# A change to a kernel

A Trainium2 kernel in raw Bass. Each change is traced through the code before it is run; then its result is given, and at the end why.

## The inputs

From the reference program:

~~~python
kernel_name = 'mk_vit_tower_cls_d1_tok_img768_r4_c7cd54'
~~~

The reference program's inputs, by name, type and shape:

~~~text
x: float32 [64, 3, 96, 96]
cls_tok: float32 [1, 1, 192]
L0_tok_W: float32 [192, 768]
L0_tok_b: float32 [192]
L0_tok_pos_embed: float32 [1, 36, 192]
L0_attn_w_q: float32 [8, 192, 96]
L0_attn_w_k: float32 [8, 192, 96]
L0_attn_w_v: float32 [8, 192, 96]
L0_attn_w_o: float32 [8, 96, 192]
L0_attn_rel_emb: float32 [8, 199, 96, 1]
L0_ffn_g1: float32 [192]
L0_ffn_b1: float32 [192]
L0_ffn_g2: float32 [192]
L0_ffn_b2: float32 [192]
L0_ffn_Wr: float32 [192]
L0_ffn_br: float32 []
L0_ffn_Wq: float32 [192, 192]
L0_ffn_bq: float32 [192]
L0_ffn_Wk: float32 [192, 192]
L0_ffn_bk: float32 [192]
L0_ffn_Wv: float32 [192, 192]
L0_ffn_bv: float32 [192]
L0_ffn_Wo: float32 [192, 192]
L0_ffn_bo: float32 [192]
L0_ffn_Wm: float32 [192, 192]
L0_ffn_bm: float32 [192]
L0_ffn_W1: float32 [192, 768]
L0_ffn_bf1: float32 [768]
L0_ffn_W2: float32 [768, 192]
L0_ffn_bf2: float32 [192]
~~~

## The kernel

This version passes the check below. Parts that the changes do not touch are left out, as marked.

~~~python
from contextlib import ExitStack
import concourse.bass as bass
from concourse import mybir
F32 = mybir.dt.float32
ALU = mybir.AluOpType
ACT = mybir.ActivationFunctionType
AX_X = mybir.AxisListType.X
BATCH, CHANNELS, SIDE, PATCH = 64, 3, 96, 16
HP = SIDE // PATCH
NP = HP * HP
TOK = NP + 1
E = 192
EC = E // 2
GB = 3
GT = GB * TOK
G = 2
RB = G * GB
RT = G * GT
RUNS = -(-BATCH // RB)
LAST_B = BATCH - (RUNS - 1) * RB
PD = CHANNELS * PATCH * PATCH
PC = PD // 128
H1, D1 = 8, 96
QUAD = 4
UNITS = (H1 // QUAD) * G
QCH = QUAD * D1 // 128
CHUNKS = (H1 // QUAD) * QCH
TAIL = 128 - D1
assert TAIL * QCH == D1
H2, D2 = 12, 16
HC = EC // D2
SEL = 6
GS = GB * SEL
RS = G * GS
FF = 768
FC = FF // 128
MAX_DIST = 100
REL = 2 * TOK - 1
EPS = 1e-5
NEG = -1e30
XP = CHANNELS * RB * HP
TW = HP // 2
CONST = {}
_at = 0
for _name, _n in (("ident", 128), ("same", GT), ("lower", GT), ("apart", GB), ("slot", GS),
                  ("headmask", HC), ("apart2", GT), ("shift", REL)):
    CONST[_name] = (_at, _at + _n)
    _at += _n
CONST_COLS = _at
class Signal:
    def __init__(self, sem, per_run, early):
        self.sem, self.per_run, self.early = sem, per_run, early
    def at(self, run, k=None):
        return (run + self.early) * self.per_run + (self.per_run if k is None else k)
    def before(self, run):
        assert self.early
        return run * self.per_run + self.per_run
def vit_block(nc, a):
    with ExitStack() as ctx:
        def sb(name, shape):
            return ctx.enter_context(nc.sbuf_tensor(name, shape, F32))
        def bank(name):
            return ctx.enter_context(nc.psum_tensor(name, [128, 512], F32))
        def sem(name):
            return ctx.enter_context(nc.semaphore(name))
        def signal(name, per_run=1, early=0):
            return Signal(sem(name), per_run, early)
        const = sb("const", [128, CONST_COLS])
        def cst(name, p=128):
            lo, hi = CONST[name]
            return const[0:p, lo:hi]
        ident = cst("ident")
        w_raw = sb("w_raw", [EC, 2, PD])
        w_tok = sb("w_tok", [128, PC, E])
        pos_tok = sb("pos_tok", [GT, E])
        b_tok = sb("b_tok", [GT, E])
        w_q = sb("w_q", [EC, 2, CHUNKS, 128])
        w_k = sb("w_k", [EC, 2, CHUNKS, 128])
        w_v = sb("w_v", [EC, 2, H1 * D1])
        w_o = sb("w_o", [128, FC, E])
        rel = sb("rel", [REL, H1, D1])
        place = sb("place", [REL, TOK, GT])
        rel_sum = sb("rel_sum", [REL, H1])
        pos_bias = sb("pos_bias", [GT, H1, GT])
        cols = sb("cols", [EC, 8, 2])
        g1, b1, g2, b2, bq, bk, bv, wr = (cols[:, n, :] for n in range(8))
        vec_rows = sb("vec_rows", [8, E])
        b_ff1_rows = sb("b_ff1_rows", [FC, 128])
        wr_all = sb("wr_all", [EC, 2, GT])
        br_neg = sb("br_neg", [GT, 1])
# ... lines 91 to 104 left out
        x_t = sb("x_t", [128, PC, RT])
# ... lines 106 to 139 left out
        sel = sb("sel", [GT, G, RS])
# ... lines 141 to 149 left out
        mix_t = sb("mix_t", [EC + 1, 2, RT])
# ... lines 151 to 164 left out
        ctx2_t = sb("ctx2_t", [EC + 1, 2, RS])
# ... lines 166 to 178 left out
        bank_proj = [bank("bank_proj0"), bank("bank_proj1")]
        bank_score = bank("bank_score")
        bank_turn = bank("bank_turn")
        bank_pv = bank("bank_pv")
        bank_front = bank("bank_front")
        bank_back = [bank("bank_back0"), bank("bank_back1")]
        ld_tok, ld_attn, ld_back = sem("ld_tok"), sem("ld_attn"), sem("ld_back")
        zeroed = sem("zeroed")
        wt_turned, wt_copied = sem("wt_turned"), sem("wt_copied")
        pos_ready = sem("pos_ready")
        rel_summed, rel_placed, bias_ready = sem("rel_summed"), sem("rel_placed"), sem("bias_ready")
        vector_passed, pool_passed = sem("vector_passed"), sem("pool_passed")
        place_ready = sem("place_ready")
        cols_turned, cols_ready = sem("cols_turned"), sem("cols_ready")
        wr_ready, power_ready = sem("wr_ready"), sem("power_ready")
        x_loaded = sem("x_loaded")
# ... lines 195 to 241 left out
        def cols_of(g):
            return slice(g * GT, (g + 1) * GT)
        def half(k):
            return slice(k * EC, (k + 1) * EC)
        def exists(run):
            return type(run) is not int or 0 <= run < RUNS
        UNIT = [(quad, g) for quad in range(H1 // QUAD) for g in range(G)]
        block = ctx.enter_context(nc.Block())
        @block.sync
        def _(sp):
            sp.sem_inc(y_stored.sem, y_stored.per_run)
            def load_x(first, images):
                for c in range(CHANNELS):
                    sp.dma_start(
                        x_rows[c * RB * HP:c * RB * HP + images * HP].rearrange("p a w b -> p (a w b)"),
                        a["x"][bass.ds(first, images), c].rearrange("b (r q) w -> b r (q w)", q=PATCH),
                    ).then_inc(x_loaded, 16)
            def store(run, first, images):
                sp.wait_ge(y_ready.sem, y_ready.at(run))
                out = a["out"].rearrange("b t e -> (b t) e")
                for g in range(-(-images // GB)):
                    n = min(GB, images - g * GB) * TOK
                    sp.dma_start(out[bass.ds(first * TOK + g * GT, n)], y[0:n, g]).then_inc(y_stored.sem, 16)
            load_x(0, RB)
            sp.dma_start(const[:], a["consts"]).then_inc(ld_tok, 16)
            sp.dma_start(w_raw[:], a["L0_tok_W"].rearrange("(k e) d -> e k d", e=EC)).then_inc(ld_tok, 16)
            sp.wait_ge(zeroed, 2)
            for b in range(GB):
                rows = slice(b * TOK + 1, (b + 1) * TOK)
                sp.dma_start(pos_tok[rows], a["L0_tok_pos_embed"][0]).then_inc(ld_tok, 16)
                sp.dma_start(pos_tok[b * TOK:b * TOK + 1], a["cls_tok"][0]).then_inc(ld_tok, 16)
                sp.dma_start(b_tok[rows], a["L0_tok_b"].rearrange("(o e) -> o e", o=1).broadcast_to([NP, E])).then_inc(ld_tok, 16)
            src = a["L0_attn_w_v"].rearrange("h (k e) d -> k e h d", e=EC)
            for k in range(2):
                sp.dma_start(w_v[:, k].rearrange("p (h d) -> p h d", h=H1), src[k]).then_inc(ld_attn, 16)
            for w, name in ((w_q, "w_q"), (w_k, "w_k")):
                for k in range(2):
                    for quad in range(H1 // QUAD):
                        dst = w[:, k, quad * QCH:(quad + 1) * QCH]
                        heads = a["L0_attn_" + name][quad * QUAD:(quad + 1) * QUAD, half(k)]
                        sp.dma_start(dst[:, :, 0:D1], heads[0:QCH].rearrange("h e d -> e h d")).then_inc(ld_attn, 16)
                        sp.dma_start(dst[:, :, D1:128], heads[QCH].rearrange("e (n t) -> e n t", t=TAIL)).then_inc(ld_attn, 16)
            for w, name in ((w_q2, "Wq"), (w_k2, "Wk"), (w_v2, "Wv"), (w_o2, "Wo"), (w_m, "Wm"), (w_ff1, "W1")):
                sp.dma_start(w[0:EC], a["L0_ffn_" + name].rearrange("(k e) d -> e k d", e=EC)).then_inc(ld_back, 16)
            sp.dma_start(w_ff2[:], a["L0_ffn_W2"].rearrange("(k e) d -> e k d", e=128)).then_inc(ld_back, 16)
            def reload_x(run, images):
                sp.wait_ge(x_split_done.sem, x_split_done.at(run - 1))
                load_x(run * RB, images)
            reload_x(1, RB)
            reload_x(2, RB)
            with sp.Fori(0, RUNS - 4) as i:
                reload_x(i + 3, RB)
                store(i, i * RB, RB)
            reload_x(RUNS - 1, LAST_B)
            for run in range(RUNS - 4, RUNS):
                store(run, run * RB, RB if run < RUNS - 1 else LAST_B)
            sp.wait_ge(y_stored.sem, y_stored.at(RUNS - 1))
        @block.gpsimd
        def _(pool):
            pool.memset(power[:], -0.5).then_inc(power_ready, 1)
            pool.memset(power2[:], -0.5).then_inc(power_ready, 1)
            pool.memset(zero[:], 0.0).then_inc(power_ready, 1)
            pool.wait_ge(power_ready, 3)
            def keep_h(run):
                pool.wait_ge(h_ready.sem, h_ready.at(run))
                pool.tensor_tensor(h_keep[:], h[:], zero[:], ALU.add).then_inc(h_kept.sem, 1)
            def ln1(run):
                pool.wait_ge(ve1_done.sem, ve1_done.at(run))
                pool.tensor_tensor(rstd1[:], ve1[:], power[:], ALU.pow).then_inc(rstd1_done.sem, 1)
            def shift(run, u):
                pool.wait_ge(rowmax_done.sem, rowmax_done.at(run, u + 1))
                if u >= 2:
                    pool.wait_ge(probs_ready.sem, probs_ready.at(run, u - 1))
                pool.tensor_tensor(shifted[:, u % 2], logits[:, u % 2],
                                   rowmax[:, u % 2].unsqueeze(2).broadcast_to([GT, QUAD, GT]),
                                   ALU.subtract).then_inc(shifted_done.sem, 1)
            def ln2(run):
                pool.wait_ge(ve2_done.sem, ve2_done.at(run))
                pool.tensor_tensor(rstd2[:], ve2[:], power2[:], ALU.pow).then_inc(rstd2_done.sem, 1)
            def outer_residual(run):
                pool.tensor_tensor(h2_b[:], h2[:], b_ff2[:].unsqueeze(1).broadcast_to([GT, G, E]),
                                   ALU.add).then_inc(h2b_ready.sem, 1)
            def weigh(run):
                pool.wait_ge(n2t_ready.sem, n2t_ready.at(run))
                pool.wait_ge(score_step.sem, score_step.at(run))
                pool.tensor_tensor(weighted[:], n2_t[:],
                                   score[0:EC].unsqueeze(1).broadcast_to([EC, 2, RT]),
                                   ALU.mult).then_inc(weighted_done.sem, 1)
            def mix(run):
                pool.wait_ge(pool_step.sem, pool_step.at(run))
                pool.tensor_tensor(spread[:].rearrange("p k (b t) -> p k b t", t=TOK),
                                   pooled_n[:].unsqueeze(3).broadcast_to([EC, 2, RB, TOK]),
                                   score[0:EC].rearrange("p (b t) -> p b t", t=TOK).unsqueeze(1).broadcast_to([EC, 2, RB, TOK]),
                                   ALU.mult).then_inc(mix_step.sem, 1)
                pool.wait_ge(mix_step.sem, mix_step.at(run, 1))
                pool.tensor_tensor(mix_t[0:EC], spread[:], n2_t[:], ALU.add).then_inc(mix_step.sem, 1)
            def norm2(run):
                pool.wait_ge(den2_done.sem, den2_done.at(run))
                pool.wait_ge(exp2_done.sem, exp2_done.at(run))
                pool.tensor_tensor(probs2[:], exp2[:], den2_inv[:].unsqueeze(2).broadcast_to([HC * GS, 4, GT]),
                                   ALU.mult).then_inc(probs2_ready.sem, 1)
            def ln3(run):
                pool.wait_ge(ve3_done.sem, ve3_done.at(run))
                pool.tensor_tensor(rstd3[:], ve3[:], power[:], ALU.pow).then_inc(rstd3_done.sem, 1)
            def add_h3(run):
                pool.wait_ge(h3_ready.sem, h3_ready.at(run))
                pool.wait_ge(h2b_ready.sem, h2b_ready.at(run))
                pool.tensor_tensor(h3_b[:], h3[:], h2_b[:], ALU.add).then_inc(h3b_ready.sem, 1)
            def body(i):
                back, front, ahead = i, i + 1, i + 2
                b, f, a = exists(back), exists(front), exists(ahead)
                if b:
                    weigh(back)
                    mix(back)
                if f:
                    keep_h(front)
                if b:
                    outer_residual(back)
                if f:
                    shift(front, 0)
                if b:
                    norm2(back)
                if f:
                    shift(front, 1)
                    shift(front, 2)
                if b:
                    ln3(back)
                if f:
                    shift(front, 3)
                if a:
                    ln1(ahead)
                if b:
                    add_h3(back)
                if f:
                    ln2(front)
            body(-2)
            pool.wait_ge(ld_back, LD_BACK)
            body(-1)
            with pool.Fori(0, RUNS - 2) as i:
# ... lines 381 to 384 left out
        def _(act):
            act.sem_inc(qk_copied.sem, qk_copied.per_run)
            act.sem_inc(ctx1_copied.sem, ctx1_copied.per_run)
            act.dma_start(w_o[:], a["L0_attn_w_o"].rearrange("h d e -> (h d) e").rearrange("(k p) e -> p k e", p=128)).then_inc(ld_attn, 16)
            act.dma_start(rel[:], a["L0_attn_rel_emb"][:, MAX_DIST - TOK:MAX_DIST - TOK + REL].rearrange("h r d o -> r h (d o)")).then_inc(ld_attn, 16)
            for n, name in enumerate(("g1", "b1", "g2", "b2", "bq", "bk", "bv", "Wr")):
                act.dma_start(vec_rows[n:n + 1], a["L0_ffn_" + name].rearrange("(o e) -> o e", o=1)).then_inc(ld_back, 16)
            act.dma_start(br_neg[:], a["L0_ffn_br"].rearrange("(o e) -> o e", o=1).broadcast_to([GT, 1])).then_inc(ld_back, 16)
            act.dma_start(b_ff1_rows[:], a["L0_ffn_bf1"].rearrange("(m p) -> m p", p=128)).then_inc(ld_back, 16)
            act.dma_start(b_ff2[:], a["L0_ffn_bf2"].rearrange("(o e) -> o e", o=1).broadcast_to([GT, E])).then_inc(ld_back, 16)
            act.dma_start(w_o2[EC:EC + 1, 1], a["L0_ffn_bo"].rearrange("(o e) -> o e", o=1)).then_inc(ld_back, 16)
            act.dma_start(w_m[EC:EC + 1, 1], a["L0_ffn_bm"].rearrange("(o e) -> o e", o=1)).then_inc(ld_back, 16)
            def copy_x(run, j):
                hf, tri = j // 2, j % 2
# ... lines 399 to 405 left out
            def copy_n1(run):
                act.wait_ge(n1_turned.sem, n1_turned.at(run))
                act.copy(n1_t[:].rearrange("p k t -> p (k t)"), bank_front[0:EC, 0:2 * RT]).then_inc(n1_copied.sem, 1)
            def copy_v(run, j):
                g, part = j // 2, j % 2
                act.wait_ge(v_done.sem, v_done.at(run, j + 1))
                act.copy(v[:, g, part * QUAD:(part + 1) * QUAD, 0:D1],
                         bank_proj[j % 2][0:GT, 0:QUAD * D1].rearrange("p (h d) -> p h d", h=QUAD)).then_inc(v_copied.sem, 1)
            def copy_qk(run, j):
                quad, n = j // QCH, j % QCH
                act.wait_ge(qk_done.sem, qk_done.at(run, j + 1))
                src = bank_proj[j % 2][:, 0:2 * RT].rearrange("p (a t) -> p a t", a=2)
                act.copy(qk[:, quad * QUAD + n], src[0:D1]).then_inc(qk_copied.sem, 1)
                act.copy(qk[n * TAIL:(n + 1) * TAIL, quad * QUAD + QCH], src[D1:128]).then_inc(qk_copied.sem, 1)
            def exp1(run, u):
                act.wait_ge(shifted_done.sem, shifted_done.at(run, u + 1))
                act.activation(probs[:, u % 2], shifted[:, u % 2], ACT.Exp).then_inc(probs_ready.sem, 1)
            def copy_probs(run, u):
                act.wait_ge(probs_turned.sem, probs_turned.at(run, u + 1))
                act.copy(probs_t[:, u % 2].rearrange("p h t -> p (h t)"), bank_turn[0:GT, 0:QUAD * GT]).then_inc(probs_copied.sem, 1)
            def copy_ctx1(run, u):
                quad, g = UNIT[u]
                act.wait_ge(ctx1_turned.sem, ctx1_turned.at(run, u + 1))
                act.copy(ctx1_t[:, 3 * quad:3 * quad + 3, cols_of(g)],
                         bank_turn[:, 0:3 * GT].rearrange("p (k t) -> p k t", k=3)).then_inc(ctx1_copied.sem, 1)
            def exp_score(run):
                act.wait_ge(z_done.sem, z_done.at(run))
                act.activation(score_e[:], bank_back[0][0:GT, 0:RT], ACT.Exp, bias=br_neg[:], scale=-1.0).then_inc(score_exp.sem, 1)
            def copy_k2(run):
                act.wait_ge(k2_done.sem, k2_done.at(run))
                for k in range(2):
                    act.activation(k2_t[:, k], bank_back[1][0:EC, k * RT:(k + 1) * RT], ACT.Identity,
                                   bias=bk[:, k:k + 1]).then_inc(k2_copied.sem, 1)
            def copy_v2(run):
                act.wait_ge(v2_done.sem, v2_done.at(run))
                act.copy(v2[:].rearrange("p g e -> p (g e)"), bank_back[0][0:GT, 0:G * E]).then_inc(v2_copied.sem, 1)
            def copy_q2(run):
                act.wait_ge(q2_done.sem, q2_done.at(run))
                for k in range(2):
                    act.activation(q2_t[:, k], bank_back[0][0:EC, k * RS:(k + 1) * RS], ACT.Identity,
                                   bias=bq[:, k:k + 1]).then_inc(q2_copied.sem, 1)
            def exp_2(run):
                act.wait_ge(max2_done.sem, max2_done.at(run))
                for j in range(4):
                    act.activation(exp2[:, j], logits2[:, j], ACT.Exp, bias=negmax2[:, j:j + 1],
                                   accum_out=den2[:, j:j + 1]).then_inc(exp2_done.sem, 1)
            def copy_p2(run):
                act.wait_ge(p2_turned.sem, p2_turned.at(run))
                act.copy(probs2_t[:].rearrange("p j t -> p (j t)"), bank_back[0][0:GT, 0:4 * HC * GS]).then_inc(p2_copied.sem, 1)
            def copy_attn2(run):
                act.wait_ge(ao_done.sem, ao_done.at(run))
                act.copy(attn2[:], bank_back[1][0:RS, 0:E]).then_inc(attn2_copied.sem, 1)
            def gelu(run, first):
                for m in range(first, first + 2):
                    if m % 2 == 0:
                        act.wait_ge(ff1_done.sem, ff1_done.at(run, m // 2 + 1))
                    act.activation(ff_t[:, m], bank_back[(m // 2 + 1) % 2][:, (m % 2) * RT:(m % 2 + 1) * RT], ACT.Gelu,
                                   bias=b_ff1[:, m:m + 1]).then_inc(gelu_done.sem, 1)
# ... lines 464 to 524 left out
                    copy_ctx1(front, 3)
                if b:
                    gelu(back, 4)
            act.wait_ge(zeroed, 6)
            body(-2)
            body(-1)
            with act.Fori(0, RUNS - 2) as i:
                body(i)
            body(RUNS - 2)
            body(RUNS - 1)
        @block.vector
        def _(dve):
            dve.memset(pos_tok[:], 0.0).then_inc(zeroed, 1)
            dve.memset(b_tok[:], 0.0).then_inc(zeroed, 1)
            dve.memset(x_t[:], 0.0).then_inc(zeroed, 1)
            dve.memset(sel[:], 0.0).then_inc(zeroed, 1)
            dve.memset(v[:, :, :, D1:D1 + 1], 1.0).then_inc(zeroed, 1)
            dve.memset(mix_t[EC:EC + 1], 1.0).then_inc(zeroed, 1)
            dve.memset(ctx2_t[EC:EC + 1], 1.0).then_inc(zeroed, 1)
            for s in (logits_ready, ctx1_ready, h2_ready, y_ready):
                dve.sem_inc(s.sem, s.per_run)
            for j in range(PC // 2):
                dve.wait_ge(wt_turned, j + 1)
                dve.tensor_copy(w_tok[:, 2 * j:2 * j + 2, :].rearrange("p c e -> p (c e)"),
                                bank_proj[j % 2][:, 0:2 * E]).then_inc(wt_copied, 1)
            dve.wait_ge(ld_tok, LD_TOK)
            dve.tensor_tensor(pos_tok[:], pos_tok[:], b_tok[:], ALU.add).then_inc(pos_ready, 1)
            shift_ap = cst("shift", REL)
            dve.tensor_copy(place[:].rearrange("p n (b q) -> p n b q", b=GB),
                            bass.AP(tensor=shift_ap.tensor, offset=shift_ap.offset,
                                    ap=[shift_ap.ap[0], [1, TOK], [0, GB], [1, TOK]])).then_inc(place_ready, 1)
            def stats(run, src, st, mv, s_st, s_mv):
                for g in range(G):
                    dve.bn_stats(st[:, g], src[:, g]).then_inc(s_st.sem, 1)
                for g in range(G):
                    dve.wait_ge(s_st.sem, s_st.at(run, g + 1))
                    dve.sem_inc(vector_passed, 1)
                    dve.bn_aggr(mv[:, g], st[:, g]).then_inc(s_mv.sem, 1)
            def standardise(dst, src, mv, rstd, done):
                for g in range(G):
                    dve.tensor_scalar(dst[:, g], src[:, g], mv[:, g, 0:1], rstd[:, g:g + 1],
                                      ALU.subtract, ALU.mult).then_inc(done.sem, 1)
            def with_eps(run, ve, mv, s_mv, done):
                dve.wait_ge(s_mv.sem, s_mv.at(run))
                dve.tensor_scalar(ve, mv[:, :, 1], EPS, None, ALU.add).then_inc(done.sem, 1)
            def ln2_stats(run):
                dve.wait_ge(h2_ready.sem, h2_ready.at(run))
                stats(run, h2, stats2, mv2, stats2_done, mv2_done)
                with_eps(run, ve2[:, 0], mv2, mv2_done, ve2_done)
                dve.tensor_scalar(ve2[:, 1], mv2[:, :, 1], 1.0 + EPS, EPS * EPS, ALU.mult, ALU.add).then_inc(ve2_done.sem, 1)
            def ln2_norm(run):
                dve.wait_ge(rstd2_done.sem, rstd2_done.at(run))
                standardise(nn2, h2, mv2, rstd2[:, 1], nn2_ready)
            def ln2_first(run):
                standardise(n2, h2, mv2, rstd2[:, 0], n2_ready)
            def add_pos(run):
                dve.wait_ge(tok_done.sem, tok_done.at(run))
                if type(run) is not int or run > 0:
                    dve.wait_ge(h_kept.sem, h_kept.at(run - 1))
                dve.tensor_tensor(h[:], bank_front[0:GT, 0:G * E].rearrange("p (g e) -> p g e", g=G),
                                  pos_tok[:].unsqueeze(1).broadcast_to([GT, G, E]), ALU.add).then_inc(h_ready.sem, 1)
            def ln1_stats(run):
                dve.wait_ge(h_ready.sem, h_ready.at(run))
                stats(run, h, stats1, mv1, stats1_done, mv1_done)
                with_eps(run, ve1[:], mv1, mv1_done, ve1_done)
            def ln1_norm(run):
                dve.wait_ge(rstd1_done.sem, rstd1_done.at(run))
                standardise(n1, h, mv1, rstd1, n1_ready)
            def gain(run, turned, src_bank, dst, gg, bb, done):
                dve.wait_ge(turned.sem, turned.at(run))
                for k in range(2):
                    dve.tensor_scalar(dst[:, k], src_bank[0:EC, k * RT:(k + 1) * RT], gg[:, k:k + 1], bb[:, k:k + 1],
                                      ALU.mult, ALU.add).then_inc(done.sem, 1)
            def route(run):
                dve.wait_ge(score_exp.sem, score_exp.at(run))
# ... lines 600 to 611 left out
                                             in1=cst("same", GT), op0=ALU.is_lt, op1=ALU.mult).then_inc(cmp_done.sem, 1)
                    dve.scalar_tensor_tensor(out=tied[:, g], in0=score[:, cols_of(g)], scalar=score_col[:, g:g + 1],
                                             in1=cst("lower", GT), op0=ALU.is_equal, op1=ALU.mult).then_inc(cmp_done.sem, 1)
# ... lines 615 to 625 left out
                    dve.tensor_scalar(sel[:, g, g * GS:(g + 1) * GS], cst("slot", GT), rank[:, g:g + 1], None,
                                      ALU.is_equal).then_inc(sel_ready.sem, 1)
# ... lines 628 to 637 left out
            def split_x(run):
                dve.wait_ge(x_loaded, (run + 1) * 16 * CHANNELS)
                if type(run) is not int or run > 0:
                    dve.wait_ge(x_turned.sem, x_turned.at(run - 1))
                dve.tensor_copy(x_split[:].rearrange("p w (a b) -> p w a b", b=PATCH),
                                x_rows[:].rearrange("p a w b -> p w a b")).then_inc(x_split_done.sem, 1)
# ... lines 644 to 665 left out
            def den_2(run):
                dve.wait_ge(exp2_done.sem, exp2_done.at(run))
                dve.reciprocal(den2_inv[:], den2[:]).then_inc(den2_done.sem, 1)
# ... lines 669 to 695 left out
            def ln2_gain(run):
                gain(run, n2_turned, bank_back[1], n2_t, g1, b1, n2t_ready)
            def residual1(run):
                dve.wait_ge(wo_done.sem, wo_done.at(run))
                dve.wait_ge(h_kept.sem, h_kept.at(run))
                dve.tensor_tensor(h2[:].rearrange("p g e -> p (g e)"), bank_front[0:GT, 0:G * E],
                                  h_keep[:].rearrange("p g e -> p (g e)"), ALU.add).then_inc(h2_ready.sem, 1)
            def merge(run):
                dve.wait_ge(n2_ready.sem, n2_ready.at(run))
                dve.wait_ge(mix_done.sem, mix_done.at(run))
                for g in range(G):
                    dve.scalar_tensor_tensor(out=mixed[:, g], in0=bank_back[0][0:GT, g * E:(g + 1) * E], scalar=unrouted[:, g:g + 1],
                                             in1=n2[:, g], op0=ALU.mult, op1=ALU.add).then_inc(mixed_done.sem, 1)
# ... lines 709 to 716 left out
            def ln3_norm(run):
                dve.wait_ge(rstd3_done.sem, rstd3_done.at(run))
                standardise(n3, h3, mv3, rstd3, n3_ready)
            def ln3_gain(run):
                gain(run, n3_turned, bank_back[0], n3_t, g2, b2, n3t_ready)
            def residual3(run):
                dve.wait_ge(ff2_done.sem, ff2_done.at(run))
                dve.wait_ge(h3b_ready.sem, h3b_ready.at(run))
                dve.wait_ge(y_stored.sem, y_stored.before(run))
                dve.tensor_tensor(y[:].rearrange("p g e -> p (g e)"), bank_back[0][0:GT, 0:G * E],
                                  h3_b[:].rearrange("p g e -> p (g e)"), ALU.add).then_inc(y_ready.sem, 1)
            def body(i):
                back, front, ahead = i, i + 1, i + 2
                b, f, a = exists(back), exists(front), exists(ahead)
                if a:
                    split_x(ahead)
                if b:
                    ln2_first(back)
                    route(back)
                    pool_scores(back)
                    copy_sel(back)
                    q2_by_head(back)
                if f:
                    softmax1(front, 0)
                if b:
                    logits_2(back)
                if f:
                    softmax1(front, 1)
                if b:
                    den_2(back)
                    own_ctx2(back)
                if f:
                    normalise1(front, 0)
                if b:
                    merge(back)
                if f:
                    normalise1(front, 1)
                    softmax1(front, 2)
                if b:
                    residual2(back)
                    ln3_norm(back)
                if a:
                    add_pos(ahead)
                if b:
                    ln3_gain(back)
                if a:
                    ln1_stats(ahead)
                if f:
                    softmax1(front, 3)
                    normalise1(front, 2)
                if a:
                    ln1_norm(ahead)
                if f:
                    normalise1(front, 3)
                    residual1(front)
                    ln2_stats(front)
                    ln2_norm(front)
                if b:
                    residual3(back)
                if f:
                    ln2_gain(front)
            body(-2)
            dve.wait_ge(ld_attn, LD_ATTN)
            dve.tensor_reduce(rel_sum[:], rel[:], AX_X, ALU.add).then_inc(rel_summed, 1)
            dve.wait_ge(rel_placed, 1)
            placed = bank_score[0:GT, 0:TOK * H1].rearrange("p (k h) -> p k h", h=H1)
            for b in range(GB):
                dve.tensor_tensor(
                    pos_bias[:, :, b * TOK:(b + 1) * TOK], placed.rearrange("p k h -> p h k"),
                    cst("apart", GT)[:, b:b + 1].unsqueeze(2).broadcast_to([GT, H1, TOK]),
                    ALU.add).then_inc(bias_ready, 1)
            dve.wait_ge(bias_ready, GB)
            dve.wait_ge(cols_turned, 1)
            dve.tensor_copy(cols[:].rearrange("p n k -> p k n"),
                            bank_turn[0:EC, 0:16].rearrange("p (k n) -> p k n", k=2)).then_inc(cols_ready, 1)
            dve.tensor_copy(b_ff1[:], bank_turn[:, 16:16 + FC]).then_inc(cols_ready, 1)
            dve.wait_ge(cols_ready, 2)
            dve.wait_ge(ld_back, LD_BACK)
            dve.tensor_copy(wr_all[:], wr.unsqueeze(2).broadcast_to([EC, 2, GT])).then_inc(wr_ready, 1)
            dve.tensor_scalar(br_neg[:], br_neg[:], -1.0, None, ALU.mult).then_inc(wr_ready, 1)
            dve.wait_ge(wr_ready, 2)
            body(-1)
            with dve.Fori(0, RUNS - 2) as i:
                body(i)
            body(RUNS - 2)
            body(RUNS - 1)
        @block.tensor
        def _(pe):
            def turn_x(run, j):
                hf, tri = j // 2, j % 2
                if j == 0:
                    pe.wait_ge(x_split_done.sem, x_split_done.at(run))
                    if type(run) is not int or run > 1:
                        pe.wait_ge(h2_ready.sem, h2_ready.at(run - 2))
                    elif run == 1:
                        pe.wait_ge(n1_copied.sem, n1_copied.at(0))
                else:
                    pe.wait_ge(x_copied.sem, x_copied.at(run, CHANNELS * j))
                for n in range(TW):
                    mm = pe.transpose(bank_front[:, n * XP:(n + 1) * XP],
                                      x_split[:, tri * TW + n, hf * 128:(hf + 1) * 128], ident[0:XP, 0:XP])
                mm.then_inc(x_turned.sem, 1)
            def tokens(run, first, last):
                if first == 0:
                    pe.wait_ge(x_copied.sem, x_copied.at(run))
                for n in range(first, last):
                    g, c = n // PC, n % PC
                    mm = pe.matmul(bank_front[0:GT, g * E:(g + 1) * E], x_t[:, c, cols_of(g)], w_tok[:, c, :],
                                   start=(c == 0), stop=(c == PC - 1))
                if last == G * PC:
                    mm.then_inc(tok_done.sem, 1)
            def turn_tokens(src, dst_bank, done):
                for k in range(2):
                    for g in range(G):
                        mm = pe.transpose(dst_bank[0:EC, k * RT + g * GT:k * RT + (g + 1) * GT], src[:, g, half(k)],
                                          ident[0:GT, 0:GT])
                mm.then_inc(done.sem, 1)
            def turn_n1(run):
                pe.wait_ge(n1_ready.sem, n1_ready.at(run))
                turn_tokens(n1, bank_front, n1_turned)
# ... lines 837 to 901 left out
            def turn_n2(run):
                pe.wait_ge(nn2_ready.sem, nn2_ready.at(run))
                turn_tokens(nn2, bank_back[1], n2_turned)
            def router(run):
                pe.wait_ge(n2t_ready.sem, n2t_ready.at(run))
                pe.wait_ge(y_ready.sem, y_ready.before(run))
                for k in range(2):
                    mm = pe.matmul(bank_back[0][0:GT, 0:RT], wr_all[:, k], n2_t[:, k], start=(k == 0), stop=(k == 1))
                mm.then_inc(z_done.sem, 1)
            def keys2(run):
                for m in range(2):
                    for k in range(2):
                        mm = pe.matmul(bank_back[1][0:EC, m * RT:(m + 1) * RT], w_k2[:, k, half(m)], n2_t[:, k],
                                       start=(k == 0), stop=(k == 1))
                mm.then_inc(k2_done.sem, 1)
# ... lines 917 to 969 left out
            def with_bias(out, lhs, w, n):
                pe.matmul(out, lhs[0:EC, 0, n], w[0:EC, 0, :], start=True, stop=False)
                return pe.matmul(out, lhs[:, 1, n], w[:, 1, :], start=False, stop=True)
            def project2(run):
                pe.wait_ge(ctx2_ready.sem, ctx2_ready.at(run))
                pe.wait_ge(own_done.sem, own_done.at(run))
                with_bias(bank_back[1][0:RS, 0:E], ctx2_t, w_o2, slice(0, RS)).then_inc(ao_done.sem, 1)
            def mix_project(run):
                pe.wait_ge(mix_step.sem, mix_step.at(run))
                pe.wait_ge(p2_copied.sem, p2_copied.at(run))
                for g in range(G):
                    mm = with_bias(bank_back[0][0:GT, g * E:(g + 1) * E], mix_t, w_m, cols_of(g))
                mm.then_inc(mix_done.sem, 1)
            def scatter(run):
                pe.wait_ge(attn2_copied.sem, attn2_copied.at(run))
                for g in range(G):
                    mm = pe.matmul(bank_back[1][0:GT, g * E:(g + 1) * E], sel_t[:, g], attn2[:], start=True, stop=True)
                mm.then_inc(scat_done.sem, 1)
            def turn_n3(run):
                pe.wait_ge(n3_ready.sem, n3_ready.at(run))
                turn_tokens(n3, bank_back[0], n3_turned)
# ... lines 991 to 1001 left out
            def ff2(run):
                pe.wait_ge(gelu_done.sem, gelu_done.at(run, 6))
                for g in range(G):
                    for m in range(FC):
                        mm = pe.matmul(bank_back[0][0:GT, g * E:(g + 1) * E], ff_t[:, m, cols_of(g)], w_ff2[:, m, :],
                                       start=(m == 0), stop=(m == FC - 1))
                mm.then_inc(ff2_done.sem, 1)
# ... lines 1009 to 1098 left out
                    ff2(back)
                if f:
                    turn_n2(front)
            pe.wait_ge(ld_tok, LD_TOK)
            for j in range(PC // 2):
                if j >= 2:
                    pe.wait_ge(wt_copied, j - 1)
                for n in range(2):
                    for k in range(2):
                        mm = pe.transpose(bank_proj[j % 2][:, n * E + k * EC:n * E + (k + 1) * EC],
                                          w_raw[:, k, (2 * j + n) * 128:(2 * j + n + 1) * 128], ident[0:EC, 0:EC])
                mm.then_inc(wt_turned, 1)
            pe.wait_ge(wt_copied, PC // 2)
            pe.wait_ge(pos_ready, 1)
            body(-2)
            pe.wait_ge(ld_back, LD_BACK)
            for k in range(2):
                pe.transpose(bank_turn[0:EC, k * 8:(k + 1) * 8], vec_rows[:, half(k)], ident[0:8, 0:8])
            pe.transpose(bank_turn[:, 16:16 + FC], b_ff1_rows[:], ident[0:FC, 0:FC]).then_inc(cols_turned, 1)
            pe.wait_ge(rel_summed, 1)
            pe.wait_ge(place_ready, 1)
            for k in range(TOK):
                mm = pe.matmul(bank_score[0:GT, k * H1:(k + 1) * H1], place[:, TOK - 1 - k],
                               rel_sum[:], start=True, stop=True)
            mm.then_inc(rel_placed, 1)
            pe.wait_ge(bias_ready, GB)
            pe.wait_ge(wr_ready, 2)
            pe.wait_ge(zeroed, 7)
            body(-1)
            with pe.Fori(0, RUNS - 2) as i:
                body(i)
            body(RUNS - 2)
            body(RUNS - 1)
LD_TOK = 16 * (2 + 3 * GB)
LD_ATTN = 16 * (2 + 2 * 2 * (H1 // QUAD) * 2 + 2)
LD_BACK = 16 * (7 + 8 + 5)
def constants():
    import numpy as np
    c = np.zeros((128, CONST_COLS), np.float32)
    def put(name, x):
        lo, hi = CONST[name]
        c[0:x.shape[0], lo:hi] = x
    t = np.arange(GT)
    same = t[:, None] // TOK == t[None, :] // TOK
    put("ident", np.eye(128, dtype=np.float32))
    put("same", same.astype(np.float32))
    put("lower", (same & (t[None, :] < t[:, None])).astype(np.float32))
    put("apart", np.where(t[:, None] // TOK == np.arange(GB)[None, :], 0.0, NEG).astype(np.float32))
    s = np.arange(GS)
    put("slot", np.where(t[:, None] // TOK == s[None, :] // SEL, s[None, :] % SEL, -1).astype(np.float32))
    put("headmask", (np.arange(EC)[:, None] // D2 == np.arange(HC)[None, :]).astype(np.float32))
    q = np.arange(HC * GS) % GS
    put("apart2", np.where(q[:, None] // SEL == t[None, :] // TOK, 0.0, NEG).astype(np.float32))
    r = np.arange(REL)
    put("shift", (r[:, None] + r[None, :] == REL - 1).astype(np.float32))
    return c
_INS = ["x", "cls_tok", "L0_tok_W", "L0_tok_b", "L0_tok_pos_embed", "L0_attn_w_q", "L0_attn_w_k", "L0_attn_w_v",
        "L0_attn_w_o", "L0_attn_rel_emb"] + ["L0_ffn_" + n for n in (
            "g1", "b1", "g2", "b2", "Wr", "br", "Wq", "bq", "Wk", "bk", "Wv", "bv", "Wo", "bo", "Wm", "bm", "W1", "bf1",
            "W2", "bf2")]
def kernel(**inputs):
# ... lines 1160 to 1164 left out
    arrays, aps = {}, {}
    for name in _INS + ["consts"]:
# ... lines 1167 to 1169 left out
        arrays[f"in_{name}_dram"] = v
        aps[name] = nc.dram_tensor(f"in_{name}_dram", v.shape, _mybir.dt.from_np(v.dtype), kind="ExternalInput").ap()
    aps["out"] = nc.dram_tensor("out_0_dram", (BATCH, TOK, E), F32, kind="ExternalOutput").ap()
    vit_block(nc, aps)
    r = _run(nc, [arrays], core_ids=[0])
    return r.results[0]["out_0_dram"]
~~~

## The check

Each version is built for the chip and then run in the instruction-level simulator with its race detector on. The run must end, and the outputs must be finite and agree with the reference within bounds. A version can fail by a data race, a semaphore race, a deadlock, NaN or inf, wrong values, a read of memory that it has not written, or a refusal by the build. The simulator fills memory that was never written with NaN and refuses most reads of bytes that still belong to an earlier tile. The race detector takes semaphore waits and drains, with what follows from them, as order. Queue order serves between TensorE's matmuls and transposes, except in the row-tile case below; on another engine it does not order a compute instruction's write after an earlier compute instruction's read, whatever the distance. It also counts as data races, when nothing orders them, two engines on one PSUM bank and 32-partition quadrant, reads included; two matmuls from different row tiles of one tiling mode into one bank and quadrant; and two Pool instructions in which different Q7 cores both read or both write the same 16 partitions, the cores being counted from each operand's start partition. A wait on an engine's compute instruction covers its earlier compute instructions. Most reads of SBUF or PSUM bytes last written under another tensor's name are refused, padding included.

## Change 1, to the kernel above

~~~diff
--- before.py
+++ after.py
@@ -42,8 +42,8 @@
 TW = HP // 2
 CONST = {}
 _at = 0
-for _name, _n in (("ident", 128), ("same", GT), ("lower", GT), ("apart", GB), ("slot", GS),
-                  ("headmask", HC), ("apart2", GT), ("shift", REL)):
+for _name, _n in (("ident", 128), ("same", GT), ("lower", GT), ("slot", GS),
+                  ("headmask", HC), ("apart2", GT)):
     CONST[_name] = (_at, _at + _n)
     _at += _n
 CONST_COLS = _at
@@ -79,8 +79,8 @@
         w_v = sb("w_v", [EC, 2, H1 * D1])
         w_o = sb("w_o", [128, FC, E])
         rel = sb("rel", [REL, H1, D1])
-        place = sb("place", [REL, TOK, GT])
         rel_sum = sb("rel_sum", [REL, H1])
+        rel_bias = sb("rel_bias", [H1, TOK, TOK])
         pos_bias = sb("pos_bias", [GT, H1, GT])
         cols = sb("cols", [EC, 8, 2])
         g1, b1, g2, b2, bq, bk, bv, wr = (cols[:, n, :] for n in range(8))
@@ -182,13 +182,14 @@
         bank_pv = bank("bank_pv")
         bank_front = bank("bank_front")
         bank_back = [bank("bank_back0"), bank("bank_back1")]
-        ld_tok, ld_attn, ld_back = sem("ld_tok"), sem("ld_attn"), sem("ld_back")
-        zeroed = sem("zeroed")
+        ld_const, ld_w, ld_pos = sem("ld_const"), sem("ld_w"), sem("ld_pos")
+        ld_rel, ld_vecs, ld_attn, ld_back = sem("ld_rel"), sem("ld_vecs"), sem("ld_attn"), sem("ld_back")
+        tok_zeroed, x_zeroed, bias_masked, zeroed = sem("tok_zeroed"), sem("x_zeroed"), sem("bias_masked"), sem("zeroed")
         wt_turned, wt_copied = sem("wt_turned"), sem("wt_copied")
         pos_ready = sem("pos_ready")
-        rel_summed, rel_placed, bias_ready = sem("rel_summed"), sem("rel_placed"), sem("bias_ready")
+        rel_summed, rel_turned = sem("rel_summed"), sem("rel_turned")
+        rel_spread, bias_written, bias_placed = sem("rel_spread"), sem("bias_written"), sem("bias_placed")
         vector_passed, pool_passed = sem("vector_passed"), sem("pool_passed")
-        place_ready = sem("place_ready")
         cols_turned, cols_ready = sem("cols_turned"), sem("cols_ready")
         wr_ready, power_ready = sem("wr_ready"), sem("power_ready")
         x_loaded = sem("x_loaded")
@@ -263,14 +264,14 @@
                     n = min(GB, images - g * GB) * TOK
                     sp.dma_start(out[bass.ds(first * TOK + g * GT, n)], y[0:n, g]).then_inc(y_stored.sem, 16)
             load_x(0, RB)
-            sp.dma_start(const[:], a["consts"]).then_inc(ld_tok, 16)
-            sp.dma_start(w_raw[:], a["L0_tok_W"].rearrange("(k e) d -> e k d", e=EC)).then_inc(ld_tok, 16)
-            sp.wait_ge(zeroed, 2)
+            sp.dma_start(w_raw[:], a["L0_tok_W"].rearrange("(k e) d -> e k d", e=EC)).then_inc(ld_w, 16)
+            sp.dma_start(rel[:], a["L0_attn_rel_emb"][:, MAX_DIST - TOK:MAX_DIST - TOK + REL].rearrange("h r d o -> r h (d o)")).then_inc(ld_rel, 16)
+            sp.wait_ge(tok_zeroed, 2)
             for b in range(GB):
                 rows = slice(b * TOK + 1, (b + 1) * TOK)
-                sp.dma_start(pos_tok[rows], a["L0_tok_pos_embed"][0]).then_inc(ld_tok, 16)
-                sp.dma_start(pos_tok[b * TOK:b * TOK + 1], a["cls_tok"][0]).then_inc(ld_tok, 16)
-                sp.dma_start(b_tok[rows], a["L0_tok_b"].rearrange("(o e) -> o e", o=1).broadcast_to([NP, E])).then_inc(ld_tok, 16)
+                sp.dma_start(pos_tok[rows], a["L0_tok_pos_embed"][0]).then_inc(ld_pos, 16)
+                sp.dma_start(pos_tok[b * TOK:b * TOK + 1], a["cls_tok"][0]).then_inc(ld_pos, 16)
+                sp.dma_start(b_tok[rows], a["L0_tok_b"].rearrange("(o e) -> o e", o=1).broadcast_to([NP, E])).then_inc(ld_pos, 16)
             src = a["L0_attn_w_v"].rearrange("h (k e) d -> k e h d", e=EC)
             for k in range(2):
                 sp.dma_start(w_v[:, k].rearrange("p (h d) -> p h d", h=H1), src[k]).then_inc(ld_attn, 16)
@@ -284,6 +285,13 @@
             for w, name in ((w_q2, "Wq"), (w_k2, "Wk"), (w_v2, "Wv"), (w_o2, "Wo"), (w_m, "Wm"), (w_ff1, "W1")):
                 sp.dma_start(w[0:EC], a["L0_ffn_" + name].rearrange("(k e) d -> e k d", e=EC)).then_inc(ld_back, 16)
             sp.dma_start(w_ff2[:], a["L0_ffn_W2"].rearrange("(k e) d -> e k d", e=128)).then_inc(ld_back, 16)
+            sp.wait_ge(rel_spread, 1)
+            sp.dma_start(a["bias_scratch"], rel_bias[:]).then_inc(bias_written, 16)
+            sp.wait_ge(bias_written, 16)
+            sp.wait_ge(bias_masked, 1)
+            for b in range(GB):
+                own_tokens = slice(b * TOK, (b + 1) * TOK)
+                sp.dma_start(pos_bias[own_tokens, :, own_tokens], a["bias_scratch"].rearrange("h q k -> q h k")).then_inc(bias_placed, 16)
             def reload_x(run, images):
                 sp.wait_ge(x_split_done.sem, x_split_done.at(run - 1))
                 load_x(run * RB, images)
@@ -298,9 +306,17 @@
             sp.wait_ge(y_stored.sem, y_stored.at(RUNS - 1))
         @block.gpsimd
         def _(pool):
+            pool.memset(pos_tok[:], 0.0).then_inc(tok_zeroed, 1)
+            pool.memset(b_tok[:], 0.0).then_inc(tok_zeroed, 1)
+            pool.memset(x_t[:], 0.0).then_inc(x_zeroed, 1)
             pool.memset(power[:], -0.5).then_inc(power_ready, 1)
             pool.memset(power2[:], -0.5).then_inc(power_ready, 1)
             pool.memset(zero[:], 0.0).then_inc(power_ready, 1)
+            pool.memset(pos_bias[:], NEG).then_inc(bias_masked, 1)
+            pool.memset(sel[:], 0.0).then_inc(zeroed, 1)
+            pool.memset(v[:, :, :, D1:D1 + 1], 1.0).then_inc(zeroed, 1)
+            pool.memset(mix_t[EC:EC + 1], 1.0).then_inc(zeroed, 1)
+            pool.memset(ctx2_t[EC:EC + 1], 1.0).then_inc(zeroed, 1)
             pool.wait_ge(power_ready, 3)
             def keep_h(run):
                 pool.wait_ge(h_ready.sem, h_ready.at(run))
@@ -385,12 +401,12 @@
         def _(act):
             act.sem_inc(qk_copied.sem, qk_copied.per_run)
             act.sem_inc(ctx1_copied.sem, ctx1_copied.per_run)
+            act.dma_start(const[:], a["consts"]).then_inc(ld_const, 16)
+            for n, name in enumerate(("g1", "b1", "g2", "b2", "bq", "bk", "bv", "Wr")):
+                act.dma_start(vec_rows[n:n + 1], a["L0_ffn_" + name].rearrange("(o e) -> o e", o=1)).then_inc(ld_vecs, 16)
+            act.dma_start(b_ff1_rows[:], a["L0_ffn_bf1"].rearrange("(m p) -> m p", p=128)).then_inc(ld_vecs, 16)
+            act.dma_start(br_neg[:], a["L0_ffn_br"].rearrange("(o e) -> o e", o=1).broadcast_to([GT, 1])).then_inc(ld_vecs, 16)
             act.dma_start(w_o[:], a["L0_attn_w_o"].rearrange("h d e -> (h d) e").rearrange("(k p) e -> p k e", p=128)).then_inc(ld_attn, 16)
-            act.dma_start(rel[:], a["L0_attn_rel_emb"][:, MAX_DIST - TOK:MAX_DIST - TOK + REL].rearrange("h r d o -> r h (d o)")).then_inc(ld_attn, 16)
-            for n, name in enumerate(("g1", "b1", "g2", "b2", "bq", "bk", "bv", "Wr")):
-                act.dma_start(vec_rows[n:n + 1], a["L0_ffn_" + name].rearrange("(o e) -> o e", o=1)).then_inc(ld_back, 16)
-            act.dma_start(br_neg[:], a["L0_ffn_br"].rearrange("(o e) -> o e", o=1).broadcast_to([GT, 1])).then_inc(ld_back, 16)
-            act.dma_start(b_ff1_rows[:], a["L0_ffn_bf1"].rearrange("(m p) -> m p", p=128)).then_inc(ld_back, 16)
             act.dma_start(b_ff2[:], a["L0_ffn_bf2"].rearrange("(o e) -> o e", o=1).broadcast_to([GT, E])).then_inc(ld_back, 16)
             act.dma_start(w_o2[EC:EC + 1, 1], a["L0_ffn_bo"].rearrange("(o e) -> o e", o=1)).then_inc(ld_back, 16)
             act.dma_start(w_m[EC:EC + 1, 1], a["L0_ffn_bm"].rearrange("(o e) -> o e", o=1)).then_inc(ld_back, 16)
@@ -525,8 +541,9 @@
                     copy_ctx1(front, 3)
                 if b:
                     gelu(back, 4)
-            act.wait_ge(zeroed, 6)
+            act.wait_ge(x_zeroed, 1)
             body(-2)
+            act.wait_ge(zeroed, 4)
             body(-1)
             with act.Fori(0, RUNS - 2) as i:
                 body(i)
@@ -534,25 +551,8 @@
             body(RUNS - 1)
         @block.vector
         def _(dve):
-            dve.memset(pos_tok[:], 0.0).then_inc(zeroed, 1)
-            dve.memset(b_tok[:], 0.0).then_inc(zeroed, 1)
-            dve.memset(x_t[:], 0.0).then_inc(zeroed, 1)
-            dve.memset(sel[:], 0.0).then_inc(zeroed, 1)
-            dve.memset(v[:, :, :, D1:D1 + 1], 1.0).then_inc(zeroed, 1)
-            dve.memset(mix_t[EC:EC + 1], 1.0).then_inc(zeroed, 1)
-            dve.memset(ctx2_t[EC:EC + 1], 1.0).then_inc(zeroed, 1)
             for s in (logits_ready, ctx1_ready, h2_ready, y_ready):
                 dve.sem_inc(s.sem, s.per_run)
-            for j in range(PC // 2):
-                dve.wait_ge(wt_turned, j + 1)
-                dve.tensor_copy(w_tok[:, 2 * j:2 * j + 2, :].rearrange("p c e -> p (c e)"),
-                                bank_proj[j % 2][:, 0:2 * E]).then_inc(wt_copied, 1)
-            dve.wait_ge(ld_tok, LD_TOK)
-            dve.tensor_tensor(pos_tok[:], pos_tok[:], b_tok[:], ALU.add).then_inc(pos_ready, 1)
-            shift_ap = cst("shift", REL)
-            dve.tensor_copy(place[:].rearrange("p n (b q) -> p n b q", b=GB),
-                            bass.AP(tensor=shift_ap.tensor, offset=shift_ap.offset,
-                                    ap=[shift_ap.ap[0], [1, TOK], [0, GB], [1, TOK]])).then_inc(place_ready, 1)
             def stats(run, src, st, mv, s_st, s_mv):
                 for g in range(G):
                     dve.bn_stats(st[:, g], src[:, g]).then_inc(s_st.sem, 1)
@@ -775,26 +775,32 @@
                     residual3(back)
                 if f:
                     ln2_gain(front)
-            body(-2)
-            dve.wait_ge(ld_attn, LD_ATTN)
+            split_x(0)
+            for j in range(PC // 2):
+                dve.wait_ge(wt_turned, j + 1)
+                dve.tensor_copy(w_tok[:, 2 * j:2 * j + 2, :].rearrange("p c e -> p (c e)"),
+                                bank_proj[j % 2][:, 0:2 * E]).then_inc(wt_copied, 1)
+            dve.wait_ge(ld_pos, LD_POS)
+            dve.tensor_tensor(pos_tok[:], pos_tok[:], b_tok[:], ALU.add).then_inc(pos_ready, 1)
+            dve.wait_ge(ld_rel, 16)
             dve.tensor_reduce(rel_sum[:], rel[:], AX_X, ALU.add).then_inc(rel_summed, 1)
-            dve.wait_ge(rel_placed, 1)
-            placed = bank_score[0:GT, 0:TOK * H1].rearrange("p (k h) -> p k h", h=H1)
-            for b in range(GB):
-                dve.tensor_tensor(
-                    pos_bias[:, :, b * TOK:(b + 1) * TOK], placed.rearrange("p k h -> p h k"),
-                    cst("apart", GT)[:, b:b + 1].unsqueeze(2).broadcast_to([GT, H1, TOK]),
-                    ALU.add).then_inc(bias_ready, 1)
-            dve.wait_ge(bias_ready, GB)
+            dve.wait_ge(pos_ready, 1)
+            add_pos(0)
+            ln1_stats(0)
+            dve.wait_ge(rel_turned, 1)
+            turned = bank_score[0:H1, TOK - 1:TOK]
+            dve.tensor_copy(rel_bias[:], bass.AP(tensor=turned.tensor, offset=turned.offset,
+                                                 ap=[turned.ap[0], [-1, TOK], [1, TOK]])).then_inc(rel_spread, 1)
+            ln1_norm(0)
             dve.wait_ge(cols_turned, 1)
             dve.tensor_copy(cols[:].rearrange("p n k -> p k n"),
                             bank_turn[0:EC, 0:16].rearrange("p (k n) -> p k n", k=2)).then_inc(cols_ready, 1)
             dve.tensor_copy(b_ff1[:], bank_turn[:, 16:16 + FC]).then_inc(cols_ready, 1)
+            dve.tensor_scalar(br_neg[:], br_neg[:], -1.0, None, ALU.mult).then_inc(wr_ready, 1)
             dve.wait_ge(cols_ready, 2)
-            dve.wait_ge(ld_back, LD_BACK)
             dve.tensor_copy(wr_all[:], wr.unsqueeze(2).broadcast_to([EC, 2, GT])).then_inc(wr_ready, 1)
-            dve.tensor_scalar(br_neg[:], br_neg[:], -1.0, None, ALU.mult).then_inc(wr_ready, 1)
             dve.wait_ge(wr_ready, 2)
+            dve.wait_ge(bias_placed, 16 * GB)
             body(-1)
             with dve.Fori(0, RUNS - 2) as i:
                 body(i)
@@ -1099,8 +1105,7 @@
                     ff2(back)
                 if f:
                     turn_n2(front)
-            pe.wait_ge(ld_tok, LD_TOK)
-            for j in range(PC // 2):
+            def turn_w(j):
                 if j >= 2:
                     pe.wait_ge(wt_copied, j - 1)
                 for n in range(2):
@@ -1108,30 +1113,37 @@
                         mm = pe.transpose(bank_proj[j % 2][:, n * E + k * EC:n * E + (k + 1) * EC],
                                           w_raw[:, k, (2 * j + n) * 128:(2 * j + n + 1) * 128], ident[0:EC, 0:EC])
                 mm.then_inc(wt_turned, 1)
-            pe.wait_ge(wt_copied, PC // 2)
-            pe.wait_ge(pos_ready, 1)
-            body(-2)
-            pe.wait_ge(ld_back, LD_BACK)
+            pe.wait_ge(ld_const, 16)
+            turn_x(0, 0)
+            pe.wait_ge(ld_w, 16)
+            turn_w(0)
+            turn_x(0, 1)
+            turn_w(1)
+            turn_x(0, 2)
+            turn_w(2)
+            turn_x(0, 3)
+            pe.wait_ge(ld_vecs, LD_VECS)
             for k in range(2):
                 pe.transpose(bank_turn[0:EC, k * 8:(k + 1) * 8], vec_rows[:, half(k)], ident[0:8, 0:8])
             pe.transpose(bank_turn[:, 16:16 + FC], b_ff1_rows[:], ident[0:FC, 0:FC]).then_inc(cols_turned, 1)
+            pe.wait_ge(wt_copied, PC // 2)
+            tokens(0, 0, G * PC)
             pe.wait_ge(rel_summed, 1)
-            pe.wait_ge(place_ready, 1)
-            for k in range(TOK):
-                mm = pe.matmul(bank_score[0:GT, k * H1:(k + 1) * H1], place[:, TOK - 1 - k],
-                               rel_sum[:], start=True, stop=True)
-            mm.then_inc(rel_placed, 1)
-            pe.wait_ge(bias_ready, GB)
+            pe.transpose(bank_score[0:H1, 0:REL], rel_sum[:], ident[0:REL, 0:REL]).then_inc(rel_turned, 1)
+            turn_n1(0)
+            pe.wait_ge(ld_attn, LD_ATTN)
+            pe.wait_ge(zeroed, 4)
+            body(-1)
             pe.wait_ge(wr_ready, 2)
-            pe.wait_ge(zeroed, 7)
-            body(-1)
+            pe.wait_ge(ld_back, LD_BACK)
             with pe.Fori(0, RUNS - 2) as i:
                 body(i)
             body(RUNS - 2)
             body(RUNS - 1)
-LD_TOK = 16 * (2 + 3 * GB)
-LD_ATTN = 16 * (2 + 2 * 2 * (H1 // QUAD) * 2 + 2)
-LD_BACK = 16 * (7 + 8 + 5)
+LD_POS = 16 * 3 * GB
+LD_VECS = 16 * 10
+LD_ATTN = 16 * (2 + 2 * 2 * (H1 // QUAD) * 2 + 1)
+LD_BACK = 16 * (7 + 3)
 def constants():
     import numpy as np
     c = np.zeros((128, CONST_COLS), np.float32)
@@ -1143,14 +1155,11 @@
     put("ident", np.eye(128, dtype=np.float32))
     put("same", same.astype(np.float32))
     put("lower", (same & (t[None, :] < t[:, None])).astype(np.float32))
-    put("apart", np.where(t[:, None] // TOK == np.arange(GB)[None, :], 0.0, NEG).astype(np.float32))
     s = np.arange(GS)
     put("slot", np.where(t[:, None] // TOK == s[None, :] // SEL, s[None, :] % SEL, -1).astype(np.float32))
     put("headmask", (np.arange(EC)[:, None] // D2 == np.arange(HC)[None, :]).astype(np.float32))
     q = np.arange(HC * GS) % GS
     put("apart2", np.where(q[:, None] // SEL == t[None, :] // TOK, 0.0, NEG).astype(np.float32))
-    r = np.arange(REL)
-    put("shift", (r[:, None] + r[None, :] == REL - 1).astype(np.float32))
     return c
 _INS = ["x", "cls_tok", "L0_tok_W", "L0_tok_b", "L0_tok_pos_embed", "L0_attn_w_q", "L0_attn_w_k", "L0_attn_w_v",
         "L0_attn_w_o", "L0_attn_rel_emb"] + ["L0_ffn_" + n for n in (
@@ -1170,6 +1179,7 @@
         arrays[f"in_{name}_dram"] = v
         aps[name] = nc.dram_tensor(f"in_{name}_dram", v.shape, _mybir.dt.from_np(v.dtype), kind="ExternalInput").ap()
     aps["out"] = nc.dram_tensor("out_0_dram", (BATCH, TOK, E), F32, kind="ExternalOutput").ap()
+    aps["bias_scratch"] = nc.dram_tensor("bias_scratch", (H1, TOK, TOK), F32, kind="Internal").ap()
     vit_block(nc, aps)
     r = _run(nc, [arrays], core_ids=[0])
     return r.results[0]["out_0_dram"]
~~~

### Trace

1. The hunks, in order.
- `CONST` loses "apart" and "shift"; `place` goes; `rel_bias [8,37,37]` is new.
- `ld_tok` splits into `ld_const`, `ld_w`, `ld_pos`. New: `ld_rel`, `ld_vecs`, `tok_zeroed`, `x_zeroed`, `bias_masked`, `rel_turned`, `rel_spread`, `bias_written`, `bias_placed`.
- SP: loads `rel`, then makes a DRAM round trip `rel_bias` → `bias_scratch` → diagonal blocks of `pos_bias`.
- Pool: takes all the memsets, plus `pos_bias` = NEG.
- ACT: loads `const` and the vectors; waits `x_zeroed` 1, then `zeroed` 4.
- DVE and PE: `body(-2)` is written out by hand; a transpose of `rel_sum` goes into `bank_score`; `ld_back` and `wr_ready` waits move.
- New `LD_*` counts and the Internal DRAM tensor.

2. Semaphore counts.
- `ld_pos`: 3 images × 3 DMAs = 9, and `LD_POS` = 16·9.
- `ld_vecs`: 8 + 1 + 1 = 10.
- `ld_attn`: 2 (`w_v`) + 2·2·2·2 = 16 + `w_o` = 19, and the constant is 2 + 16 + 1.
- `ld_back`: 6 + 1 on SP and 3 on ACT = 10.
- `zeroed`: 4 increments, waited at 4. `tok_zeroed`: 2, waited at 2. `bias_placed`: 3 × 16 = 48.
- `wr_ready` and `cols_ready` each have two increments and are waited at 2.
Every DMA wait asks for the full total, so no partial count can meet it.

3. Does the start-up deadlock? SP issues `reload_x(1)` only after `rel_spread`, `bias_written` and `bias_masked`.
- `rel_spread` needs `rel_turned`. PE gives it after `tokens(0)` and `rel_summed`; DVE raises `rel_summed` after `ld_pos`, `ld_rel` and the three `wt_turned` waits.
- PE `turn_w(2)` waits `wt_copied` 1, which needs `wt_turned` 1 from `turn_w(0)`.
- `turn_x(0, j)` for j ≥ 1 needs ACT's `copy_x`, behind `x_zeroed`, which Pool raises with no wait ahead of it.
- `ln1_norm(0)` needs Pool's `ln1(0)` in `body(-2)`, which needs only `ve1_done`.
- DVE's `split_x(1)` in `body(-1)` needs `reload_x(1)`, already freed by then.
The chain has no cycle.

4. Pool memsets among themselves. The ten memsets write different tensors. `mix_t[EC:EC + 1]` and `ctx2_t[EC:EC + 1]` start at partition 96 and each uses one core, counted from its start. Both write partition 96, as do `pos_tok`, `x_t` and `sel`, which start at partition 0, where partition 96 belongs to core 6. The race detector counts "two Pool instructions in which different Q7 cores both read or both write the same 16 partitions, the cores being counted from each operand's start partition". So:
- `pool.memset(mix_t[EC:EC + 1], 1.0)` has start partition 96; counted from there, core 0 writes partitions 96 to 111 (it touches 96).
- `pool.memset(v[:, :, :, D1:D1 + 1], 1.0)` starts at partition 0 with GT = 111 partitions (`copy_v` fills `v` from `[0:GT]`); core 6 writes partitions 96 to 110.
- `pool.memset(sel[:], 0.0)` on `[GT, G, RS]` and `pos_bias [GT, H1, GT]` have the same layout: core 6 on 96 to 110.
Different cores, 0 and 6, therefore write the same group of 16 partitions.

5. Is there an order between them? The lines from `pool.memset(pos_tok[:], 0.0)` to `pool.memset(ctx2_t[EC:EC + 1], 1.0)` follow each other with no wait. The first wait is `pool.wait_ge(power_ready, 3)`, after all ten, and it covers only the memsets up to `zero`. The Trainium skill, "GPSIMD Engine Reference", states that consecutive Pool instructions are not a barrier between the Q7 cores and that a core starts the next instruction while others still work on the previous one. Queue order is therefore no order here. In the passing version these two memsets ran on DVE. Its Pool write `mix_t[0:EC]` starts at partition 0, as do the other printed Pool operands, so the core-to-partition map was the same in each instruction. The change brings the first Pool operands that start at partition 96.

6. The same memsets against later Pool work. `keep_h(0)` writes `h_keep` on partitions 0 to 110 and `ln1(0)` writes `rstd1` likewise. `ln1(0)` waits on `ve1_done`, whose chain runs through DVE, PE, ACT and `x_zeroed`, the third memset only. Pool never waits on `zeroed`, and ACT waits on it only after `body(-2)`. So `ln1(0)` is a second unordered partner of the partition-96 memsets. One point stays open: whether the rule is applied across different tensors, or only where bytes overlap. The wording names partitions, not bytes, and `mix_t[96]` does not overlap any other Pool write in bytes. The Trainium skill does not say how a detector scopes this.

7. `bank_score`. PE writes `[0:8, 0:73]` after `rel_summed`; DVE reads after `rel_turned` 1. The pattern starts at column 36 with steps −1 and +1, so element (q, k) is column 36 − q + k, in 0 to 72, all written. The old value: `place[r, n, q]` = shift[r, n + q] = 1 where r = 72 − n − q, with n = 36 − k, so r = 36 + k − q. The values agree. The next PE write of the bank lies in `scores`, left out. PE's `turn_n1(0)` waits on `n1_ready` from `ln1_norm(0)`, which DVE issues after the `rel_bias` copy, and a wait on an engine's compute instruction covers its earlier compute instructions. That closes the bank reuse.

8. `pos_bias`. The NEG memset is ordered before the three DMAs by `bias_masked`; the scratch write before its read by `bias_written` 16; DVE reads after `bias_placed` 48. Off-diagonal blocks hold −1e30, as the old sum did after rounding. The source `rearrange("h q k -> q h k")` keeps k contiguous.

9. Moved waits.
- `br_neg` negation: behind `cols_turned`, which PE raises after `ld_vecs`.
- `pos_tok` read in `add_pos(0)`: `dve.wait_ge(pos_ready, 1)`.
- `bank_turn`: DVE copies out after `ln1_norm(0)`. PE now waits `wr_ready` 2 only after `body(-1)`, whose `turn_probs` is left out. Its input comes through `softmax1` on DVE, which follows `dve.wait_ge(wr_ready, 2)`, so the printed chain `rowmax_done` → `shift` → `exp1` orders it.
- `bank_proj`: `wt_copied` 3 precedes PE's `body(-1)`.
- `sel` memset: DVE first writes `sel` in `route(0)`, behind `score_exp` from ACT, which passed `zeroed` 4.
- `const` on DVE: covered through PE's `ld_const` wait.
- `turn_n2(0)` in `body(-1)` reads no `ld_back` tensor.
All of these close.

10. Weighing. Counts, values, bank reuse and the DMA round trip hold, and no deadlock shows. What remains is steps 4 to 6: the memsets at partition 96 stand back to back with memsets in which core 6 writes partitions 96 to 110, with no wait between them. That matches the stated Pool rule on every schedule and comes at the start of the run. The doubt is the byte-overlap scope of step 6; under the narrow reading the version would pass, with the reversed PSUM read closed by `rel_turned`. The forecast is a data race between Pool instructions.

Verdict before the run: it fails with a data race (chance of passing: 40 in 100).

### Result

The version failed with a data race.

~~~text
RaceCondition: Serialization hazard (Pool instruction with Q7 core 6 writing SBUF partitions 96-111 then Pool instruction with Q7 core 0 writing SBUF partitions 96-111): the earlier instruction is Pool instruction #13 and engine Pool is only synchronized with Pool instructions through #4 when the current instruction issues; two Q7 cores both reading, or both writing, the same 16 SBUF partitions at the same time can corrupt data and hang the Pool engine (seen on trn2 hardware). Make the Pool engine wait for the earlier instruction's completion before it issues the current one.
Earlier instruction:
I-181 :  PL Memset out=[dt.float32@v_set+96:[[1552, 111], [97, 16]]] mode=Const constant=1065353216  update:S[zeroed]++1
Current instruction:
I-182 :  PL Memset out=[dt.float32@mix_t_set+42624:[[444, 1], [1, 444]]] mode=Const constant=1065353216  update:S[zeroed]++1
~~~

## Trying a fix

Steps 4 and 5 found it: I-181, Pool #13, is the memset of `v` (core 6, partitions 96-111), and I-182 is that of `mix_t[EC:EC + 1]` (core 0, same partitions). Step 6 adds `ln1(0)`, so waits belong both before and after the two partition-96 memsets.

~~~diff
--- before.py
+++ after.py
@@ -316,6 +316,8 @@
             pool.memset(sel[:], 0.0).then_inc(zeroed, 1)
             pool.memset(v[:, :, :, D1:D1 + 1], 1.0).then_inc(zeroed, 1)
+            pool.wait_ge(zeroed, 2)
             pool.memset(mix_t[EC:EC + 1], 1.0).then_inc(zeroed, 1)
             pool.memset(ctx2_t[EC:EC + 1], 1.0).then_inc(zeroed, 1)
+            pool.wait_ge(zeroed, 4)
             pool.wait_ge(power_ready, 3)
             def keep_h(run):
~~~

`zeroed` reaches 2 with the memset of `v`, and that wait covers all earlier Pool memsets. The next two share core 0, and the wait for 4 ends them before any operand starting at partition 0. The increments after the first wait are ordered behind it, so no count races. Pool waits only on its own work, so no deadlock arises. The remaining risk is a fault in the rewritten start-up or in left-out lines that the first message hid. Chance of passing: 86 in 100.

The patched version passed the check.

The run confirms that the two waits on `zeroed` clear the reported pair and that the start-up hides no second fault that the check sees. The version was not run on a chip. The patch cures the fault with real completion waits and keeps every memset on Pool. It gives up the overlap of the two partition-96 memsets with Pool work on either side. Neither wait was run alone.

## Why change 1 failed

Two Pool instructions in which different Q7 cores both read, or both write, the same 16 partitions need a completion wait or an explicit drain between them, even when the tensors differ. This rule comes from the check's text and the message, which counts the cores from each operand's start partition and reports corruption and hangs on trn2. The Trainium skill, "GPSIMD Engine Reference", agrees that consecutive Pool instructions are no barrier. In the passing kernel both memsets ran on DVE, where no Q7 cores are involved.

The trace in hindsight. Steps 4 and 5 decided it. One count is false: steps 4 and 5 speak of ten memsets, but eleven are printed on Pool before its first wait (three for the token and `x_t` zeros, three under `power_ready`, `pos_bias`, and four under `zeroed`); the argument does not rest on the count. The result settles the doubt of step 6: the rule applies across tensors with no shared bytes. The second pair of step 6, `ln1(0)` against the partition-96 memsets, is not run alone; the patched version closes it with `pool.wait_ge(zeroed, 4)`. Resting on left-out lines: the 111 partitions of `v` in step 4, inferred from `copy_v` and confirmed by the message; `copy_x` in step 3; the partitions of `h_keep` and `rstd1` in step 6, on which the second wait of the fix rests; `scores` in step 7; `turn_probs` and `softmax1` in step 9.

To carry over. When work moves onto Pool, list each operand's start partition and count the cores from there: two instructions in which different cores both read, or both write, the same 16 partitions need a completion wait or an explicit drain between the two, whichever comes first, even when the tensors differ. Here one write started at partition 96 and the other started at 0 and reached partition 96.
